# A change to a kernel

A Trainium2 kernel in raw Bass for eight cores. Each change is traced through the code before it is run; then its result is given, and at the end why.

## The inputs

From the reference program:

~~~python
kernel_name = 'mk_recurrent_d1_jaxref_1024_9c03bb'
def setup_inputs(seed: int = 0):
    np.random.seed(seed)
    _w = jnp.asarray
    def _L0_attn_setup():
        import jax, jax.numpy as jnp
        import numpy as np
        EMBED_DIM = 1024
        NUM_HEADS = 16
        HEAD_DIM = EMBED_DIM // NUM_HEADS
        BATCH = 2
        SEQ = 2048
        key = jax.random.key(seed)
        ks = jax.random.split(key, 9)
        f16 = jnp.float16
        def w(k):
            return (jax.random.normal(k, (EMBED_DIM, EMBED_DIM), dtype=jnp.float32) * 0.02).astype(f16)
        def b(k):
            return (jax.random.normal(k, (EMBED_DIM,), dtype=jnp.float32) * 0.02).astype(f16)
        hidden = (jax.random.normal(ks[0], (BATCH, SEQ, EMBED_DIM), dtype=jnp.float32) * 0.5).astype(f16)
        return {'hidden_states': hidden, 'wq': w(ks[1]), 'bq': b(ks[2]), 'wk': w(ks[3]), 'bk': b(ks[4]), 'wv': w(ks[5]), 'bv': b(ks[6]), 'wo': w(ks[7]), 'bo': b(ks[8])}
    _L0_attn_in = _L0_attn_setup()
    def _L0_ffn_setup():
        import jax, jax.numpy as jnp
        import numpy as np
        R = 64
        key = jax.random.key(seed)
        k1, k2, k3 = jax.random.split(key, 3)
        B, S, D_IN, D_OUT = (8, 4096, 1024, 1024)
        x = jax.random.normal(k1, (B, S, D_IN), dtype=jnp.float32)
        weight = jax.random.normal(k2, (D_OUT, D_IN), dtype=jnp.float32) * (1.0 / np.sqrt(D_IN))
        disha = jax.random.normal(k3, (R, D_OUT), dtype=jnp.float32) * 0.01
        return {'x': x, 'weight': weight, 'disha': disha}
    _L0_ffn_in = _L0_ffn_setup()
    _d = {
        "L0_attn_hidden_states": _L0_attn_in["hidden_states"],
        "L0_attn_wq": _L0_attn_in["wq"],
        "L0_attn_bq": _L0_attn_in["bq"],
        "L0_attn_wk": _L0_attn_in["wk"],
        "L0_attn_bk": _L0_attn_in["bk"],
        "L0_attn_wv": _L0_attn_in["wv"],
        "L0_attn_bv": _L0_attn_in["bv"],
        "L0_attn_wo": _L0_attn_in["wo"],
        "L0_attn_bo": _L0_attn_in["bo"],
        "L0_ffn_weight": _L0_ffn_in["weight"],
        "L0_ffn_disha": _L0_ffn_in["disha"],
    }
    _x0 = _d["L0_attn_hidden_states"]
    _d["L0_attn_hidden_states"] = jax.random.normal(jax.random.fold_in(jax.random.key(seed), 1), (8, 2048, 1024), dtype=_x0.dtype)
    del _x0
    return _d
~~~

## The kernel

This version passes the check below. Lines that stand in the diff are not repeated here, as marked.

~~~python
import numpy as np
import concourse.bass as bass
import concourse.mybir as mybir
from concourse.bass_utils import run_bass_kernel_spmd
from contextlib import ExitStack
F32 = mybir.dt.float32
F16 = mybir.dt.float16
AF = mybir.ActivationFunctionType
ALU = mybir.AluOpType
T, E, H, D = 2048, 1024, 16, 64
NP = 128
NTT = T // NP
# ... lines 13 to 19 stand in the diff
    out, u = [], 0
    for tc in range(NTC):
        for p in range(NPAIR):
            for sc in range(0, 4 * tc + 4, 2):
                out.append((tc, p, [(u + i, sc + i, max(0, sc + i - 4 * tc) * NP) for i in range(2)]))
                u += 2
# ... lines 26 to 58 stand in the diff
        return n
    def evict(n):
        kind = tiles[n][0]
        order.append(("EV", n) + tiles[n])
# ... lines 63 to 79 stand in the diff
        else:
            order.append(("MM", n, 0, ECH))
            advance(ECH * MM_US)
        evict(n)
    def ln(tt):
        order.append(("LNS", tt))
        later(2.5, "LNR", tt)
# ... lines 87 to 94 stand in the diff
    for tt in range(4):
        n = tile("T", tt)
        order.append(("T", n, tt))
        evict(n)
        if tt < 2:
            order += [("LNS", tt + 2), ("LNR", tt + 2)]
        if tt < 3:
            order.append(("LNA", tt + 1))
        for h in range(2):
# ... lines 104 to 110 stand in the diff
    def fill(q, count):
        done = 0
        while done < count and (q or cur[0] is not None):
            if cur[0] is None:
                w = q.pop(0)
# ... lines 116 to 127 stand in the diff
            advance((b - a) * MM_US)
            done += b - a
            cur[1] = b
            if b == ECH:
                evict(n)
                cur[0] = None
        return done
    lag = []
    def values(b):
        tc, p, units = bs[b]
        order.append(("PV", b))
# ... lines 139 to 154 stand in the diff
            if units[0][1] == 0:
                while p > 0 and any(w[0] in "KQ" and w[1:] == (tc, p) for w in q):
# ... lines 157 to 193 stand in the diff
    for i, n in enumerate(last):
        if i >= 6:
# ... lines 196 to 209 stand in the diff
    bqk_d = nc.dram_tensor("bqk", [NP, 2 * ECH], F16, kind="ExternalInput").ap()
    bv_d = nc.dram_tensor("bv", [1, E], F16, kind="ExternalInput").ap()
    bo_d = nc.dram_tensor("bo", [1, E], F16, kind="ExternalInput").ap()
    tri_d = nc.dram_tensor("tri", [NP, NP], F16, kind="ExternalInput").ap()
    eye_d = nc.dram_tensor("eye", [NP, NP], F16, kind="ExternalInput").ap()
    out_d = nc.dram_tensor("out", [T, E], F32, kind="ExternalOutput").ap()
    base = (nc.sbuf_base + 31) // 32 * 32
    top = nc.sbuf_top
    used = 0
    def at(name, shape, dtype, off=None):
        nonlocal used
        per = int(np.prod(shape[1:])) * mybir.dt.size(dtype)
        if off is None:
            off = used
            used += (per + 31) // 32 * 32
# ... lines 225 to 245 stand in the diff
    tmp = at("tmp", [NP, 512], F32, o_xn)
    tri = at("tri_sb", [NP, NP], F16)
    eye = at("eye_sb", [NP, NP], F16)
    o_bvo = used
    bvb = at("bvb", [NP, E], F16)
    bob = at("bob", [NP, E], F16, o_bvo)
    st6 = [at(f"st6_{i}", [NP, 12], F32) for i in range(2)]
    mv = [at(f"mv_{i}", [NP, 2], F32) for i in range(2)]
    lnv = [at(f"lnv_{i}", [NP, 1], F32) for i in range(2)]
    rstd = [at(f"rstd_{i}", [NP, 1], F32) for i in range(2)]
    neg2 = at("neg2", [NP, 1], F32)
# ... lines 257 to 266 stand in the diff
    masks = list(np.cumsum([1 if sc >= 4 * tc else 0 for _, tc, _, sc, _ in UNITS]))
    nth, seen = [], {}
    for t in TILES:
        nth.append(seen.get(t[0], 0))
        seen[t[0]] = nth[-1] + 1
    o_nth = {t[1:]: nth[n] for n, t in enumerate(TILES) if t[0] == "O"}
    tile_no = {t: n for n, t in enumerate(TILES)}
    def bank_of(n):
        k = n - (len(TILES) - 8)
        if k < 0 or k >= 6:
            return n % 2
        return (n % 2) if k < 2 else 2 + (k - 2)
    with ExitStack() as ctx:
        e = ctx.enter_context
        PSS = e(nc.psum_tensor("PSS", [NP, 4, 512], F32))
        PSO = e(nc.psum_tensor("PSO", [NP, 2, 512], F32))
        PSF = e(nc.psum_tensor("PSF", [NP, 2, 512], F32))
        sem = lambda n: e(nc.semaphore(n))
        s_eye, s_tri, s_bqk16, s_bv, s_bo, s_d2 = (sem(n) for n in ("s_eye", "s_tri", "s_bqk16", "s_bv", "s_bo", "s_d2"))
        s_wv = [sem(f"s_wv{i}") for i in range(2)]
        s_wo = sem("s_wo")
        s_wqk = [sem(f"s_wqk{i}") for i in range(3)]
        s_wt = [sem(f"s_wt{i}") for i in range(2)]
        s_xf = [sem(f"s_xf{i}") for i in range(4)]
# ... lines 291 to 326 stand in the diff
                if t[0] == "WQK":
                    c = t[1]
                    if c >= 3:
                        sp.wait_ge(s_tile, tile_no["Q", (c - 3) // 8, (c - 3) % 8] + 1)
                    sp.dma_start(out=wqk[c % 3][:], in_=wqk_d[c % 8].rearrange(
                        "p (a e o) -> p a e o", a=2, e=ECH)).then_inc(s_wqk[c % 3], 16)
                elif t[0] == "XL" and t[1] >= 4:
                    tt = t[1]
# ... lines 335 to 388 stand in the diff
            def bank_free(n):
                if n >= 2 and bank_of(n) < 2:
                    before = n - 2 if n < len(TILES) - 2 else n - 6
                    pe.wait_ge(s_ev[TILES[before][0]], nth[before] + 1)
            for t in ORDER:
                if t[0] == "T":
                    _, n, tt = t
                    pe.wait_ge(s_xn, tt + 1)
                    bank_free(n)
                    for j in range(ECH):
                        ins = pe.transpose(psT[n % 2][:, j * NP:(j + 1) * NP], xn[:, j * NP:(j + 1) * NP], eye[:])
                    ins.then_inc(s_tile, 1)
                elif t[0] == "MM":
                    _, n, a, b = t
                    kind, i, j = TILES[n]
                    if a == 0:
                        bank_free(n)
                        if kind == "V":
                            pe.wait_ge(s_ev["T"], i + 1)
                            pe.wait_ge(s_wv[j], 16)
                        elif kind in "KQ":
# ... lines 410 to 416 stand in the diff
                            if bank_of(n) >= 2:
                                pe.wait_ge(s_exp, len(UNITS))
                    elif kind == "O" and i >= 12:
# ... lines 420 to 426 stand in the diff
                            l, r = wqk[(8 * i + j) % 3][:, 1, ec, :], keys(i, ec)
                        elif kind == "G":
                            l, r = XG[:, i + 1, ec, :], Weff[:, ec, j * 512:(j + 1) * 512]
                        else:
                            l, r = QA[i // 4][:, ec, i % 4 * NP:(i % 4 + 1) * NP], wo[:, ec, j * 512:(j + 1) * 512]
                        ins = pe.matmul(ps(n), l, r, start=ec == 0, stop=ec == ECH - 1)
                    if b == ECH:
                        ins.then_inc(s_tile, 1)
                elif t[0] == "S":
                    tc, p, units = BS[t[1]]
                    if units[0][1] == 0:
                        pe.wait_ge(s_ev["K"], 8 * tc + p + 1)
                        pe.wait_ge(s_ev["Q"], 8 * tc + p + 1)
                    for i, (u, sc, off) in enumerate(units):
                        if u >= 2:
                            pe.wait_ge(s_exp, u - 1)
                        for h in range(2):
                            ins = pe.matmul(PSS[:, 2 * i + h, off:512],
                                            KT[64 * h:64 * h + 64, p, sc * NP:(sc + 1) * NP],
                                            QA[tc][64 * h:64 * h + 64, p, off:512], start=True, stop=True)
                        ins.then_inc(s_s, 1)
                elif t[0] == "PV":
                    tc, p, units = BS[t[1]]
                    for u, sc, off in units:
                        if sc >= 4 * tc:
                            pe.wait_ge(s_mask, int(masks[u]))
# ... lines 453 to 468 stand in the diff
                    if tt < 4:
                        x = xfirst[tt]
                        dve.wait_ge(s_xf[tt], 16)
                    else:
                        x = xin[tt % 2]
                        dve.wait_ge(s_x[tt % 2], 16 * (tt // 2 - 1))
                    if tt >= 2:
                        dve.wait_ge(s_mv, tt - 1)
                    dve.bn_stats(st6[tt % 2][:, 0:6], x[:, 0:512]).then_inc(s_st, 1)
                    dve.bn_stats(st6[tt % 2][:, 6:12], x[:, 512:1024]).then_inc(s_st, 1)
                    dve.wait_ge(s_st, 2 * tt + 2)
                    if tt >= 2:
                        dve.wait_ge(s_xn, tt - 1)
                    dve.bn_aggr(mv[tt % 2][:], st6[tt % 2][:]).then_inc(s_mv, 1)
                elif t[0] == "LNA":
                    tt = t[1]
                    dve.wait_ge(s_rstd, tt + 1)
                    if tt >= 1:
                        dve.wait_ge(s_tile, tile_no["T", tt - 1] + 1)
                    x = xfirst[tt] if tt < 4 else xin[tt % 2]
# ... lines 489 to 499 stand in the diff
                elif t[0] == "EV" and t[2] == "V":
# ... lines 501 to 510 stand in the diff
                elif t[0] == "EV" and t[2] in "KQ":
                    _, n, kind, tc, p = t
                    if kind == "K" and tc + p == 0:
                        dve.wait_ge(s_bqk16, 16)
                        dve.tensor_copy(bqk[:], bqk16[:]).then_inc(s_cst, 1)
                        dve.wait_ge(s_cst, 1)
                    dve.wait_ge(s_tile, n + 1)
                    if kind == "K":
                        dve.tensor_scalar(KT[:, p, tc * 512:(tc + 1) * 512], ps(n), bqk[:, p:p + 1], None,
# ... lines 520 to 560 stand in the diff
            act.preload_act_table_set(EXP_SET)
            act.wait_ge(s_cst0, 1)
            for t in ORDER:
                if t[0] == "LNR":
                    tt = t[1]
                    act.wait_ge(s_mv, tt + 1)
                    if tt >= 2:
                        act.wait_ge(s_xn, tt - 1)
                    act.activation(lnv[tt % 2][:], mv[tt % 2][:, 1:2], AF.Ln, bias=epsc[:]).then_inc(s_ln, 1)
                    act.wait_ge(s_ln, tt + 1)
                    act.activation(rstd[tt % 2][:], lnv[tt % 2][:], AF.Exp, scale=-0.5).then_inc(s_rstd, 1)
                elif t[0] == "SILU":
                    act.preload_act_table(AF.Silu)
                elif t[0] == "EXP":
                    act.preload_act_table_set(EXP_SET)
                elif t[0] == "EV" and t[2] == "G":
                    _, n, _, tt, h = t
# ... lines 578 to 595 stand in the diff
                    tc, p, units = BS[t[1]]
                    for u, sc, off in units:
                        if sc >= 4 * tc:
                            pool.wait_ge(s_exp, u + 1)
                            a = PT[u % 6][:, :, off:off + NP]
                            pool.tensor_tensor(a, a, tri2, ALU.mult).then_inc(s_mask, 1)
# ... lines 602 to 619 stand in the diff
    x = np.asarray(inputs["L0_attn_hidden_states"])
    wq = np.asarray(inputs["L0_attn_wq"])
    wk = np.asarray(inputs["L0_attn_wk"])
    wv = np.asarray(inputs["L0_attn_wv"])
    wo = np.asarray(inputs["L0_attn_wo"])
    bq = np.asarray(inputs["L0_attn_bq"])
    bk = np.asarray(inputs["L0_attn_bk"])
    bv = np.asarray(inputs["L0_attn_bv"])
    bo = np.asarray(inputs["L0_attn_bo"])
    w = np.asarray(inputs["L0_ffn_weight"])
    disha = np.asarray(inputs["L0_ffn_disha"])
    def by_pair(a):
        return a.reshape(NPAIR, NP, ECH, NP).transpose(0, 3, 2, 1)
    def by_row(a):
# ... lines 634 to 640 stand in the diff
        bv=np.ascontiguousarray(bv.reshape(1, E)),
        bo=np.ascontiguousarray(bo.reshape(1, E)),
        tri=np.triu(np.ones((NP, NP), dtype=f16)),
        eye=np.eye(NP, dtype=f16),
    )
    return [dict(x=np.ascontiguousarray(x[b]), **common) for b in range(8)]
def kernel(**inputs):
    in_maps = make_inputs(inputs)
    nc = build_program()
    res = run_bass_kernel_spmd(nc, in_maps, core_ids=list(range(8)))
    return np.stack([res.results[b]["out"] for b in range(8)], axis=0)
~~~

## The check

Each version is built for the chip and then run in the instruction-level simulator with its race detector on. The run must end, and the outputs must be finite and agree with the reference within bounds. A version can fail by a data race, a semaphore race, a deadlock, NaN or inf, wrong values, a read of memory that it has not written, or a refusal by the build. The simulator fills memory that was never written with NaN and refuses most reads of bytes that still belong to an earlier tile.

## Change 1, to the kernel above

~~~diff
--- before.py
+++ after.py
@@ -13,7 +13,6 @@
 ECH = E // NP
 NTC = 4
 NPAIR = H // 2
-VW = 130
 MM_US = 0.2155
 EXP_SET = "natural_log_exp_and_others"
 def batches():
@@ -26,33 +25,48 @@
     return out
 def fillers(tc):
     q = []
-    if tc < 3:
-        n = 4 * (tc + 1)
-        for p in range(1, NPAIR):
-            q += [("K", tc, p), ("Q", tc, p)]
+    n = 4 * (tc + 1)
+    for p in range(1, NPAIR):
+        q += [("K", tc, p), ("Q", tc, p)]
+        if tc < 3:
             if 2 <= p <= 5:
                 q.append(("T", n + p - 2))
             if p <= 4:
                 q.append(("LN", n + p - 1))
+        if tc == 0 and p >= 4:
+            q += [("WEFF", 2 * p - 8), ("WEFF", 2 * p - 7)]
+        if tc == 1 and p <= 4:
+            q += [("WEFF", 2 * p + 6), ("WEFF", 2 * p + 7)]
+        if (tc, p) in GATES:
+            q.append(("GB",) + GATES[tc, p])
+    if tc < 3:
         q += [("V", tt, h) for tt in range(n, n + 4) for h in range(2)]
         q += [("K", tc + 1, 0), ("Q", tc + 1, 0)]
+        if (tc, 8) in GATES:
+            q.append(("GB",) + GATES[tc, 8])
     else:
-        for p in range(1, NPAIR):
-            q += [("K", tc, p), ("Q", tc, p)]
+        q += [("GB", 14, 15), ("WO",), ("GAP", 40)]
         q += [("O", tt, h) for tt in range(12) for h in range(2)]
     return q
-GATES = {(1, 4): 0, (2, 4): 1, (3, 3): 2, (3, 6): 3}
+GATES = {(1, 5): (0, 1), (1, 8): (2, 3), (2, 2): (4, 5), (2, 5): (6, 7), (2, 8): (8, 9), (3, 3): (10, 11),
+         (3, 7): (12, 13)}
+WEIGHT = {"T": 2, "LN": 0, "WEFF": 0, "WO": 0, "GB": 4 * ECH}
+BOUNDARY = 16
+def weight(w):
+    return w[1] if w[0] == "GAP" else WEIGHT.get(w[0], ECH)
 def schedule():
     order, due, tiles = [], [], []
     now = [0.0]
     bs = batches()
     def later(us, *token):
         due.append((now[0] + us, len(due), token))
+    burst = [False]
     def advance(us):
         now[0] += us
         for d in sorted(x for x in due if x[0] <= now[0]):
-            due.remove(d)
-            order.append(d[2])
+            if not (burst[0] and d[2][0] in ("LNR", "LNA", "XL")):
+                due.remove(d)
+                order.append(d[2])
     def tile(kind, *which):
         n = len(tiles)
         tiles.append((kind,) + which)
@@ -63,17 +77,16 @@
         if kind == "Q" and tiles[n][1] * 8 + tiles[n][2] + 3 < 32:
             order.append(("WQK", tiles[n][1] * 8 + tiles[n][2] + 3))
         if kind == "V" and tiles[n][1:] == (NTT - 1, 1):
-            order.append(("WO",))
+            order.append(("BO",))
         if kind == "O":
-            later(2.0, "ST", tiles[n][1], tiles[n][2])
-    def start(n):
-        if tiles[n][0] == "O":
-            if tiles[n][2] == 0:
-                order.append(("XR", tiles[n][1]))
-            order.append(("XB", tiles[n][1], tiles[n][2]))
+            tt, h = tiles[n][1:]
+            later(2.5, "ST", tt, h)
+            if h == 1 and tt + 2 < 12:
+                later(2.5, "XR", tt + 2)
+            if (tt, h) == (3, 1):
+                order.append(("XF",))
     def whole(kind, *which):
         n = tile(kind, *which)
-        start(n)
         if kind == "T":
             order.append(("T", n) + which)
             advance(0.6)
@@ -87,8 +100,6 @@
         later(4.0, "LNA", tt)
         if tt + 2 < NTT:
             later(5.5, "XL", tt + 2)
-    for tt in range(4):
-        order.append(("XL", tt))
     for c in range(3):
         order.append(("WQK", c))
     order += [("LNS", 0), ("LNR", 0), ("LNS", 1), ("LNR", 1), ("LNA", 0)]
@@ -104,7 +115,7 @@
             whole("V", tt, h)
     for tt in (4, 5):
         order.append(("XL", tt))
-    order.append(("WEFF",))
+    order += [("WL", 0), ("WL", 1)]
     whole("K", 0, 0)
     whole("Q", 0, 0)
     cur = [None, 0]
@@ -116,12 +127,32 @@
                 if w[0] == "LN":
                     ln(w[1])
                     continue
+                if w[0] == "WEFF":
+                    order.append(w)
+                    if w[1] + 2 < 2 * ECH:
+                        order.append(("WL", w[1] + 2))
+                    continue
+                if w[0] == "WO":
+                    order.append(w)
+                    continue
+                if w[0] == "GAP":
+                    done += w[1]
+                    continue
                 if w[0] == "T":
                     whole(*w)
                     done += 2
                     continue
+                if w[0] == "GB":
+                    order.append(("SILU",))
+                    burst[0] = True
+                    for tt in w[1:]:
+                        for h in range(2):
+                            whole("G", tt, h)
+                    burst[0] = False
+                    order.append(("EXP",))
+                    done += 4 * ECH
+                    continue
                 cur[0], cur[1] = tile(*w), 0
-                start(cur[0])
             n, a = cur
             b = min(ECH, a + count - done)
             order.append(("MM", n, a, b))
@@ -139,16 +170,19 @@
         advance(sum(2 * (512 - off) for _, _, off in units) / 2400)
         if units[1][1] == 4 * tc + 3:
             k = tc * 8 + p
-            order.append(("OST", k))
+            order.append(("LNK", k))
             if k < 31:
-                later(5.0, "RCP", k)
-                later(8.0, "BC", k)
-                later(11.0, "NRM", k)
+                later(2.2, "NRM", k)
+            return True
+        return False
+    xb = [(tt, h) for tt in range(12, 16) for h in range(2)]
     for tc in range(NTC):
         q = fillers(tc)
-        total = sum({"T": 2, "LN": 0}.get(w[0], ECH) for w in q)
-        weight = sum(1024 - u[0][2] - u[1][2] for c, _, u in bs if c == tc)
+        total = sum(weight(w) for w in q)
+        columns = sum(1024 - u[0][2] - u[1][2] for c, _, u in bs if c == tc)
         seen = emitted = 0
+        if tc == 3:
+            order += [("XR", 0), ("XR", 1)]
         for b, (c, p, units) in enumerate(bs):
             if c != tc:
                 continue
@@ -157,37 +191,24 @@
                     emitted += fill(q, ECH)
                 if cur[0] is not None and tiles[cur[0]][0] in "KQ":
                     emitted += fill(q, ECH - cur[1])
-                if (tc, p) in GATES:
-                    if cur[0] is not None:
-                        emitted += fill(q, ECH - cur[1])
-                    g = GATES[tc, p]
-                    order.append(("SILU",))
-                    for tt in range(4 * g, 4 * g + 4):
-                        for h in range(2):
-                            whole("G", tt, h)
-                    order.append(("EXP",))
-            order.append(("S", b))
+            order += [("S", b), ("E", b, 0)]
             n = sum(512 - off for _, _, off in units)
             advance(n / 2400 + 0.2)
             lag.append(b)
-            if len(lag) > 2:
-                values(lag.pop(0))
+            end = len(lag) > 2 and values(lag.pop(0))
+            order.append(("E", b, 1))
+            if tc == 3 and p >= 6 and units[0][1] % 4 == 2 and xb:
+                order.append(("XB",) + xb.pop(0))
             seen += n
-            want = total * seen // weight - emitted
+            want = max(total * seen // columns - emitted, BOUNDARY if end else 0)
             if want > 0:
                 emitted += fill(q, want)
         emitted += fill(q, 10000)
     while lag:
         values(lag.pop(0))
     last = [tile("O", tt, h) for tt in range(12, 16) for h in range(2)]
-    order.append(("RCP", 31))
-    order.append(("BC", 31))
-    for n in last[:3]:
-        start(n)
     for n in last[:6]:
         order.append(("MM", n, 0, ECH - 1))
-        advance(7 * MM_US)
-    advance(100.0)
     order.append(("NRM", 31))
     for n in last[:6]:
         order.append(("MM", n, ECH - 1, ECH))
@@ -196,14 +217,14 @@
             order.append(("MM", n, 0, ECH))
         order.append(("EV", n) + tiles[n])
         order.append(("ST",) + tiles[n][1:])
-        if i + 3 < 8:
-            start(last[i + 3])
+    advance(100.0)
+    assert not due and not xb
     return order, tiles
 def build_program():
     nc = bass.Bass("TRN2", target_bir_lowering=False)
     x_d = nc.dram_tensor("x", [T, E], F16, kind="ExternalInput").ap()
     wqk_d = nc.dram_tensor("wqk", [NPAIR, NP, 2 * ECH * NP], F16, kind="ExternalInput").ap()
-    wv_d = nc.dram_tensor("wv", [NP, ECH, E], F16, kind="ExternalInput").ap()
+    wv_d = nc.dram_tensor("wv", [2, NP, ECH, 512], F16, kind="ExternalInput").ap()
     wo_d = nc.dram_tensor("wo", [NP, ECH, E], F16, kind="ExternalInput").ap()
     wT_d = nc.dram_tensor("wT", [E, E], F32, kind="ExternalInput").ap()
     disha_d = nc.dram_tensor("disha", [64, E], F32, kind="ExternalInput").ap()
@@ -225,21 +246,22 @@
         assert base + off + per <= top, (name, off, per, top - base)
         return nc.alloc_sbuf_tensor_at(name, shape, dtype, offset=base + off)
     KT = at("KT", [NP, ECH, T], F16)
-    Vp = at("Vp", [NP, NTT, NPAIR, VW], F16)
+    Vp = at("Vp", [NP, NTT, NPAIR, 192], F16)
     XG = at("XG", [NP, NTT + 1, ECH, NP], F16)
     o_QA = used
-    QA = [at(f"QA{i}", [NP, ECH, 512], F16) for i in range(NTC)]
+    QA = [at(f"QA{i}", [NP, ECH, 512], F16) for i in range(NTC - 1)]
+    o_weff = used
     Weff = at("Weff", [NP, ECH, E], F16)
-    o_wvo = used
-    wv = at("wv_sb", [NP, ECH, E], F16)
-    wo = at("wo_sb", [NP, ECH, E], F16, o_wvo)
+    o_wv = used
+    wv = at("wv_sb", [NP, 2, ECH, 512], F16)
+    wo = at("wo_sb", [NP, ECH, E], F16, o_weff)
+    QA.append(at("QA3", [NP, ECH, 512], F16, o_wv))
+    esb = [at(f"esb{i}", [NP, 512], F32, o_wv + 8192 + 2048 * i) for i in range(4)]
+    o_wqk = used
     wqk = [at(f"wqk{i}", [NP, 2, ECH, NP], F16) for i in range(3)]
     o_PT = used
     PT = [at(f"PT{i}", [NP, 2, 512], F16) for i in range(6)]
-    stage = [at(f"stage{i}", [NP, 2, 512], F16) for i in range(2)]
-    Rb = [at(f"Rb{i}", [NP, 512], F16) for i in range(2)]
-    o_esb = used
-    esb = [at(f"esb{i}", [NP, 512], F32) for i in range(3)]
+    Rb = [at(f"Rb{i}", [NP, 512], F32) for i in range(2)]
     xin = [at(f"xin{i}", [NP, E], F16) for i in range(2)]
     o_xn = used
     xn = at("xn", [NP, E], F16)
@@ -257,10 +279,12 @@
     epsc = at("epsc", [NP, 1], F32)
     bqk16 = at("bqk16", [NP, 2 * ECH], F16)
     bqk = at("bqk", [NP, 2 * ECH], F32)
-    lsp = [at(f"lsp{i}", [NP, 8], F16) for i in range(2)]
     xfirst = [at(f"xfirst{i}", [NP, E], F16, o_PT + 2048 * i) for i in range(4)]
-    wbuf = [at(f"wbuf{i}", [NP, E], F32, o_QA + 2 * 8192 + 4096 * i) for i in range(2)]
-    D2 = at("D2", [NP, E], F32, o_esb)
+    wbuf = [at(f"wbuf{i}", [NP, 512], F32, o_QA + 2 * 8192 + 2048 * i) for i in range(2)]
+    D2 = at("D2", [NP, E], F32, o_QA + 2 * 8192 + 4096)
+    xlast = [at(f"xlast{i}", [NP, E], F16, o_QA + 2048 * i) for i in range(4)]
+    elast = [at(f"elast{i}", [NP, 512], F32, o_wqk + 2048 * i) for i in range(6)]
+    tlast = [at(f"tlast{i}", [NP, 512], F32, o_PT + 2048 * i) for i in range(6)]
     ORDER, TILES = schedule()
     BS = batches()
     UNITS = [(u, tc, p, sc, off) for tc, p, units in BS for u, sc, off in units]
@@ -291,36 +315,34 @@
         s_x = [sem(f"s_x{i}") for i in range(2)]
         s_ones, s_cst, s_cst0, s_weff = sem("s_ones"), sem("s_cst"), sem("s_cst0"), sem("s_weff")
         s_st, s_mv, s_ln, s_rstd, s_xn = (sem(n) for n in ("s_st", "s_mv", "s_ln", "s_rstd", "s_xn"))
+        s_xl = sem("s_xl")
         s_tile = sem("s_tile")
         s_ev = {k: sem(f"s_ev{k}") for k in "TVKQGO"}
         s_s, s_exp, s_mask, s_pv = sem("s_s"), sem("s_exp"), sem("s_mask"), sem("s_pv")
-        s_ost, s_rcp, s_nrm = sem("s_ost"), sem("s_rcp"), sem("s_nrm")
-        s_lrow = [sem(f"s_lrow{i}") for i in range(2)]
-        s_rrow = [sem(f"s_rrow{i}") for i in range(2)]
-        s_rb = [sem(f"s_rb{i}") for i in range(2)]
-        s_bog, s_xb, s_add = sem("s_bog"), sem("s_xb"), sem("s_add")
-        s_out = [sem(f"s_out{i}") for i in range(3)]
+        s_lnl, s_rb, s_nrm = sem("s_lnl"), sem("s_rb"), sem("s_nrm")
+        s_mul, s_add, s_addp, s_bog, s_xb = (sem(n) for n in ("s_mul", "s_add", "s_addp", "s_bog", "s_xb"))
+        s_out = [sem(f"s_out{i}") for i in range(4)]
+        s_outlast = sem("s_outlast")
         block = e(nc.Block())
         def ps(n):
             b = bank_of(n)
             return PSF[:, b, :] if b < 2 else PSS[:, b - 2, :]
         psT = [PSF.ap().bitcast(F16)[:, i, :] for i in range(2)]
         tri2 = bass.AP(tri.ap().tensor, tri.ap().offset, [list(tri.ap().ap[0]), [0, 2], [1, NP]])
-        vones = Vp[:, :, :, 64:66].rearrange("p t q c -> p (t q) c")
-        def spread(row):
-            return bass.AP(row.tensor, row.offset, [list(row.ap[0]), [0, 64], [1, 512]])
+        def out_buffer(m):
+            return esb[m % 4] if m < 26 else elast[m - 26]
         def keys(tc, ec):
             return XG[:, 4 * tc + 1:4 * tc + 5, ec, :]
         @block.sync
         def sync_program(sp):
             sp.dma_start(out=xfirst[0][:], in_=x_d[0:NP, :]).then_inc(s_xf[0], 16)
             sp.dma_start(out=eye[:], in_=eye_d).then_inc(s_eye, 16)
-            for tt in range(1, 4):
+            for tt in range(1, 3):
                 sp.dma_start(out=xfirst[tt][:], in_=x_d[tt * NP:(tt + 1) * NP, :]).then_inc(s_xf[tt], 16)
-            for h in range(2):
-                sp.dma_start(out=wv[:, :, h * 512:(h + 1) * 512],
-                             in_=wv_d[:, :, h * 512:(h + 1) * 512]).then_inc(s_wv[h], 16)
+            sp.dma_start(out=wv[:, 0], in_=wv_d[0]).then_inc(s_wv[0], 16)
+            sp.dma_start(out=xfirst[3][:], in_=x_d[3 * NP:4 * NP, :]).then_inc(s_xf[3], 16)
             sp.dma_start(out=bvb[:], in_=bv_d.to_broadcast([NP, E])).then_inc(s_bv, 16)
+            sp.dma_start(out=wv[:, 1], in_=wv_d[1]).then_inc(s_wv[1], 16)
             sp.dma_start(out=bqk16[:], in_=bqk_d).then_inc(s_bqk16, 16)
             sp.dma_start(out=tri[:], in_=tri_d).then_inc(s_tri, 16)
             for t in ORDER:
@@ -335,54 +357,44 @@
                     if tt >= 6:
                         sp.wait_ge(s_xn, tt - 1)
                     sp.dma_start(out=xin[tt % 2][:], in_=x_d[tt * NP:(tt + 1) * NP, :]).then_inc(s_x[tt % 2], 16)
-                elif t[0] == "WEFF":
-                    sp.dma_start(out=D2[0:64, :], in_=disha_d).then_inc(s_d2, 16)
-                    sp.dma_start(out=D2[64:128, :], in_=disha_d).then_inc(s_d2, 16)
-                    for ec in range(ECH):
-                        if ec >= 2:
-                            sp.wait_ge(s_weff, ec - 1)
-                        sp.dma_start(out=wbuf[ec % 2][:], in_=wT_d[ec * NP:(ec + 1) * NP, :]).then_inc(s_wt[ec % 2], 16)
-                elif t[0] == "WO":
-                    sp.wait_ge(s_tile, tile_no["V", NTT - 1, 1] + 1)
-                    sp.dma_start(out=wo[:], in_=wo_d).then_inc(s_wo, 16)
+                elif t[0] == "WL":
+                    i, ec, h = t[1], t[1] // 2, t[1] % 2
+                    if i == 0:
+                        sp.dma_start(out=D2[0:64, :], in_=disha_d).then_inc(s_d2, 16)
+                        sp.dma_start(out=D2[64:128, :], in_=disha_d).then_inc(s_d2, 16)
+                    if i >= 2:
+                        sp.wait_ge(s_weff, i - 1)
+                    sp.dma_start(out=wbuf[h][:], in_=wT_d[ec * NP:(ec + 1) * NP, h * 512:(h + 1) * 512]).then_inc(
+                        s_wt[h], 16)
+                elif t[0] == "BO":
                     sp.wait_ge(s_ev["V"], 2 * NTT)
                     sp.dma_start(out=bob[:], in_=bo_d.to_broadcast([NP, E])).then_inc(s_bo, 16)
-                elif t[0] == "OST":
-                    k = t[1]
-                    sp.wait_ge(s_ost, k + 1)
-                    sp.dma_start(out=lsp[k % 2][0:64, :], in_=stage[k % 2][64:65, 0, :].rearrange(
-                        "o (a b) -> o a b", b=8)).then_inc(s_lrow[k % 2], 16)
-                    sp.dma_start(out=lsp[k % 2][64:128, :], in_=stage[k % 2][63:64, 1, :].rearrange(
-                        "o (a b) -> o a b", b=8)).then_inc(s_lrow[k % 2], 16)
-                elif t[0] == "RCP":
-                    k = t[1]
-                    sp.wait_ge(s_rcp, k + 1)
-                    for h in range(2):
-                        sp.dma_start(out=stage[k % 2][96 + h:97 + h, 0, :].rearrange("o (a b) -> o a b", b=8),
-                                     in_=lsp[k % 2][64 * h:64 * h + 64, :]).then_inc(s_rrow[k % 2], 16)
-                elif t[0] == "BC":
-                    k = t[1]
-                    sp.wait_ge(s_rrow[k % 2], 32 * (k // 2 + 1))
-                    if k >= 2:
-                        sp.wait_ge(s_nrm, k - 1)
-                    for h in range(2):
-                        sp.dma_start(out=Rb[k % 2][64 * h:64 * h + 64, :],
-                                     in_=spread(stage[k % 2][96 + h:97 + h, 0, :])).then_inc(s_rb[k % 2], 16)
+                elif t[0] == "WO":
+                    sp.wait_ge(s_tile, tile_no["G", NTT - 1, 1] + 1)
+                    sp.dma_start(out=wo[:], in_=wo_d).then_inc(s_wo, 16)
                 elif t[0] == "XR":
                     tt = t[1]
-                    if tt >= 2:
-                        sp.wait_ge(s_xb, o_nth[tt - 2, 1] + 1)
+                    if tt < 2:
+                        sp.wait_ge(s_xn, 15 + tt)
                     else:
-                        sp.wait_ge(s_xn, NTT)
+                        sp.wait_ge(s_add, 2 * tt - 2)
                     sp.dma_start(out=xin[tt % 2][:], in_=x_d[tt * NP:(tt + 1) * NP, :]).then_inc(s_x[tt % 2], 16)
+                elif t[0] == "XF":
+                    sp.wait_ge(s_tile, tile_no["O", 3, 1] + 1)
+                    for i in range(4):
+                        sp.dma_start(out=xlast[i][:], in_=x_d[(12 + i) * NP:(13 + i) * NP, :]).then_inc(s_xl, 16)
                 elif t[0] == "ST":
                     _, tt, h = t
                     m = o_nth[tt, h]
-                    sp.wait_ge(s_add, m + 1)
+                    if m >= 24 and m % 2 == 0:
+                        sp.wait_ge(s_addp, (m - 24) // 2 + 1)
+                    else:
+                        sp.wait_ge(s_add, m + 1 if m < 24 else 24 + (m - 24) // 2 + 1)
                     sp.dma_start(out=out_d[tt * NP:(tt + 1) * NP, h * 512:(h + 1) * 512],
-                                 in_=esb[m % 3][:]).then_inc(s_out[m % 3], 16)
-            for i in range(3):
-                sp.wait_ge(s_out[i], 16 * len(range(i, 32, 3)))
+                                 in_=out_buffer(m)[:]).then_inc(s_out[m % 4] if m < 26 else s_outlast, 16)
+            for i in range(4):
+                sp.wait_ge(s_out[i], 16 * len(range(i, 26, 4)))
+            sp.wait_ge(s_outlast, 16 * 6)
         @block.tensor
         def tensor_program(pe):
             pe.wait_ge(s_eye, 16)
@@ -410,7 +422,7 @@
                             pe.wait_ge(s_ev["T"], 4 * i + 4)
                             pe.wait_ge(s_wqk[(8 * i + j) % 3], 16 * ((8 * i + j) // 3 + 1))
                         elif kind == "G":
-                            pe.wait_ge(s_weff, ECH)
+                            pe.wait_ge(s_weff, 2 * ECH)
                         else:
                             pe.wait_ge(s_nrm, 8 * (i // 4) + 8 - (b < ECH and i >= 12))
                             pe.wait_ge(s_wo, 16)
@@ -420,7 +432,7 @@
                         pe.wait_ge(s_nrm, 32)
                     for ec in range(a, b):
                         if kind == "V":
-                            l, r = XG[:, i + 1, ec, :], wv[:, ec, j * 512:(j + 1) * 512]
+                            l, r = XG[:, i + 1, ec, :], wv[:, j, ec, :]
                         elif kind == "K":
                             l, r = wqk[(8 * i + j) % 3][:, 0, ec, :], keys(i, ec)
                         elif kind == "Q":
@@ -453,16 +465,17 @@
                         else:
                             pe.wait_ge(s_exp, u + 1)
                         if sc == 0 and u > 0:
-                            pe.wait_ge(s_ost, 8 * tc + p)
+                            pe.wait_ge(s_nrm, 8 * tc + p)
                         pe.wait_ge(s_ev["V"], 2 * sc + p // 4 + 1)
+                        if u == 0:
+                            pe.wait_ge(s_ones, 1)
                         first, last = sc == 0, sc == 4 * tc + 3
                         pe.matmul(PSO[:, 0, off:512], Vp[:, sc, p, 0:128], PT[u % 6][:, 0, off:512],
                                   start=first, stop=last)
-                        pe.matmul(PSO[:, 1, off:512], Vp[:, sc, p, 2:130], PT[u % 6][:, 1, off:512],
+                        pe.matmul(PSO[:, 1, off:512], Vp[:, sc, p, 64:192], PT[u % 6][:, 1, off:512],
                                   start=first, stop=last).then_inc(s_pv, 1)
         @block.vector
         def vector_program(dve):
-            dve.memset(vones, 1.0).then_inc(s_ones, 1)
             for t in ORDER:
                 if t[0] == "LNS":
                     tt = t[1]
@@ -489,11 +502,13 @@
                     dve.tensor_scalar(xn[:], x[:], mv[tt % 2][:, 0:1], rstd[tt % 2][:],
                                       ALU.subtract, ALU.mult).then_inc(s_xn, 1)
                 elif t[0] == "WEFF":
-                    dve.wait_ge(s_d2, 32)
-                    for ec in range(ECH):
-                        dve.wait_ge(s_wt[ec % 2], 16 * (ec // 2 + 1))
-                        dve.tensor_add(Weff[:, ec, :], wbuf[ec % 2][:], D2[:]).then_inc(s_weff, 1)
-                elif t[0] == "EV" and t[2] == "T":
+                    ec, h = t[1] // 2, t[1] % 2
+                    c = slice(h * 512, (h + 1) * 512)
+                    if t[1] == 0:
+                        dve.wait_ge(s_d2, 32)
+                    dve.wait_ge(s_wt[h], 16 * (ec + 1))
+                    dve.tensor_add(Weff[:, ec, c], wbuf[h][:], D2[:, c]).then_inc(s_weff, 1)
+                elif t[0] == "EV" and t[2] == "T" and t[3] >= 4:
                     _, n, _, tt = t
                     dve.wait_ge(s_tile, n + 1)
                     dve.tensor_copy(XG[:, tt + 1, :, :].rearrange("p a b -> p (a b)"), psT[n % 2]).then_inc(s_ev["T"], 1)
@@ -501,10 +516,9 @@
                     _, n, _, tt, h = t
                     if tt + h == 0:
                         dve.wait_ge(s_bv, 16)
-                        dve.wait_ge(s_ones, 1)
                     dve.wait_ge(s_tile, n + 1)
                     v = Vp[:, tt, 4 * h:4 * h + 4, :]
-                    v = bass.AP(v.tensor, v.offset, [list(v.ap[0]), [VW, 4], [66, 2], [1, 64]])
+                    v = bass.AP(v.tensor, v.offset, [list(v.ap[0]), [192, 4], [128, 2], [1, 64]])
                     dve.tensor_tensor(v, ps(n).rearrange("p (a b c) -> p a b c", a=4, b=2),
                                       bvb[:, h * 512:(h + 1) * 512].rearrange("p (a b c) -> p a b c", a=4, b=2),
                                       ALU.add).then_inc(s_ev["V"], 1)
@@ -520,41 +534,45 @@
                                           ALU.add).then_inc(s_ev["K"], 1)
                     else:
                         if tc == 2 and p == 0:
-                            dve.wait_ge(s_weff, ECH)
+                            dve.wait_ge(s_weff, 2 * ECH)
                         dve.tensor_scalar(QA[tc][:, p, :], ps(n), bqk[:, 8 + p:9 + p], None,
                                           ALU.add).then_inc(s_ev["Q"], 1)
                 elif t[0] == "EV" and t[2] == "O":
                     _, n, _, tt, h = t
                     m = nth[n]
+                    c = slice(h * 512, (h + 1) * 512)
+                    g = XG[:, tt, 4 * h:4 * h + 4, :].rearrange("p a b -> p (a b)")
                     dve.wait_ge(s_tile, n + 1)
-                    if m >= 1:
-                        dve.wait_ge(s_add, m)
                     dve.wait_ge(s_ev["G"], 2 * tt + h + 1)
-                    g = XG[:, tt, 4 * h:4 * h + 4, :].rearrange("p a b -> p (a b)")
-                    dve.tensor_tensor(tmp[:], ps(n), g, ALU.mult).then_inc(s_ev["O"], 1)
-                    dve.wait_ge(s_xb, m + 1)
-                    dve.wait_ge(s_ev["O"], m + 1)
-                    dve.tensor_tensor(esb[m % 3][:], esb[m % 3][:], tmp[:], ALU.add).then_inc(s_add, 1)
-                elif t[0] == "OST":
-                    k = t[1]
-                    tc, p = k // 8, k % 8
-                    dve.wait_ge(s_pv, sum(8 * (4 * c + 4) for c in range(tc)) + (p + 1) * (4 * tc + 4))
-                    if k >= 2:
-                        dve.wait_ge(s_nrm, k - 1)
-                    dve.tensor_copy(stage[k % 2][0:66, 0, :], PSO[0:66, 0, :])
-                    dve.tensor_copy(stage[k % 2][:, 1, :], PSO[:, 1, :]).then_inc(s_ost, 1)
-                elif t[0] == "RCP":
-                    k = t[1]
-                    dve.wait_ge(s_lrow[k % 2], 32 * (k // 2 + 1))
-                    with nc.allow_low_precision(reason="1/l in f16"):
-                        dve.reciprocal(lsp[k % 2][:], lsp[k % 2][:]).then_inc(s_rcp, 1)
+                    if m < 24:
+                        if m == 0:
+                            dve.wait_ge(s_bo, 16)
+                        else:
+                            dve.wait_ge(s_add, m)
+                        dve.tensor_tensor(tmp[:], ps(n), bob[:, c], ALU.add).then_inc(s_ev["O"], 1)
+                        dve.wait_ge(s_ev["O"], m + 1)
+                        dve.tensor_tensor(tmp[:], tmp[:], g, ALU.mult).then_inc(s_mul, 1)
+                        dve.wait_ge(s_mul, m + 1)
+                        dve.wait_ge(s_x[tt % 2], 16 * (6 + tt // 2 + 1))
+                        if m >= 4:
+                            dve.wait_ge(s_out[m % 4], 16 * (m // 4))
+                        dve.tensor_tensor(esb[m % 4][:], tmp[:], xin[tt % 2][:, c], ALU.add).then_inc(s_add, 1)
+                    else:
+                        if m == 30:
+                            dve.wait_ge(s_addp, 1)
+                            dve.wait_ge(s_add, 25)
+                        t_m = tlast[(m - 24) % 6]
+                        dve.tensor_tensor(t_m[:], ps(n), g, ALU.mult).then_inc(s_ev["O"], 1)
+                        if m % 2 == 1:
+                            dve.wait_ge(s_ev["O"], m + 1)
+                            dve.wait_ge(s_xb, m - 23)
+                            dve.tensor_tensor(out_buffer(m)[:], out_buffer(m)[:], t_m[:], ALU.add).then_inc(s_add, 1)
                 elif t[0] == "NRM":
                     k = t[1]
                     tc, p = k // 8, k % 8
-                    dve.wait_ge(s_rb[k % 2], 32 * (k // 2 + 1))
-                    dve.wait_ge(s_ost, k + 1)
-                    dve.tensor_tensor(QA[tc][0:64, p, :], stage[k % 2][0:64, 0, :], Rb[k % 2][0:64, :], ALU.mult)
-                    dve.tensor_tensor(QA[tc][64:128, p, :], stage[k % 2][64:128, 1, :], Rb[k % 2][64:128, :],
+                    dve.wait_ge(s_rb, k + 1)
+                    dve.tensor_tensor(QA[tc][0:64, p, :], PSO[0:64, 0, :], Rb[k % 2][0:64, :], ALU.mult)
+                    dve.tensor_tensor(QA[tc][64:128, p, :], PSO[64:128, 1, :], Rb[k % 2][64:128, :],
                                       ALU.mult).then_inc(s_nrm, 1)
         @block.scalar
         def scalar_program(act):
@@ -578,18 +596,35 @@
                     act.wait_ge(s_tile, n + 1)
                     g = XG[:, tt, 4 * h:4 * h + 4, :].rearrange("p a b -> p (a b)")
                     act.activation(g, ps(n), AF.Silu).then_inc(s_ev["G"], 1)
-                elif t[0] == "S":
+                elif t[0] == "EV" and t[2] == "T" and t[3] < 4:
+                    _, n, _, tt = t
+                    act.wait_ge(s_tile, n + 1)
+                    act.activation(XG[:, tt + 1, :, :].rearrange("p a b -> p (a b)"), psT[n % 2],
+                                   AF.Copy).then_inc(s_ev["T"], 1)
+                elif t[0] == "E":
                     tc, p, units = BS[t[1]]
-                    for i, (u, sc, off) in enumerate(units):
-                        act.wait_ge(s_s, u + 1)
-                        if u >= 6:
-                            act.wait_ge(s_pv, u - 5)
-                        act.activation(PT[u % 6][:, :, off:512], PSS[:, 2 * i:2 * i + 2, off:512],
-                                       AF.Exp, bias=neg2[:], scale=0.125).then_inc(s_exp, 1)
+                    u, sc, off = units[t[2]]
+                    act.wait_ge(s_s, u + 1)
+                    if u >= 6:
+                        act.wait_ge(s_pv, u - 5)
+                    act.activation(PT[u % 6][:, :, off:512], PSS[:, 2 * t[2]:2 * t[2] + 2, off:512],
+                                   AF.Exp, bias=neg2[:], scale=0.125).then_inc(s_exp, 1)
+                elif t[0] == "LNK":
+                    k = t[1]
+                    tc, p = k // 8, k % 8
+                    act.wait_ge(s_pv, sum(8 * (4 * c + 4) for c in range(tc)) + (p + 1) * (4 * tc + 4))
+                    if k >= 2:
+                        act.wait_ge(s_nrm, k - 1)
+                    R = Rb[k % 2]
+                    act.activation(R[0:64, :], PSO[64:128, 0, :], AF.Ln)
+                    act.activation(R[64:128, :], PSO[0:64, 1, :], AF.Ln).then_inc(s_lnl, 1)
+                    act.wait_ge(s_lnl, k + 1)
+                    act.activation(R[:], R[:], AF.Exp, scale=-1.0).then_inc(s_rb, 1)
         @block.gpsimd
         def gpsimd_program(pool):
             pool.memset(neg2[:], -2.0)
             pool.memset(epsc[:], 1e-5).then_inc(s_cst0, 1)
+            pool.memset(Vp[:, :, :, 64:128].rearrange("p t q c -> p (t q) c"), 1.0).then_inc(s_ones, 1)
             pool.wait_ge(s_tri, 16)
             for t in ORDER:
                 if t[0] == "S":
@@ -602,18 +637,26 @@
                 elif t[0] == "XB":
                     _, tt, h = t
                     m = o_nth[tt, h]
-                    if m == 0:
+                    c = slice(h * 512, (h + 1) * 512)
+                    if m == 24:
                         pool.wait_ge(s_bo, 16)
-                        pool.wait_ge(s_weff, ECH)
-                    if m >= 3:
-                        pool.wait_ge(s_out[m % 3], 16 * (m // 3))
+                        pool.wait_ge(s_xl, 64)
+                        pool.wait_ge(s_tile, tile_no["Q", 3, 7] + 1)
+                    if m < 26:
+                        pool.wait_ge(s_out[m % 4], 16 * (m // 4))
                     pool.wait_ge(s_ev["G"], 2 * tt + h + 1)
                     g = XG[:, tt, 4 * h:4 * h + 4, :].rearrange("p a b -> p (a b)")
-                    pool.tensor_tensor(esb[m % 3][:], bob[:, h * 512:(h + 1) * 512], g, ALU.mult).then_inc(s_bog, 1)
-                    pool.wait_ge(s_bog, m + 1)
-                    pool.wait_ge(s_x[tt % 2], 16 * (6 + tt // 2 + 1))
-                    pool.tensor_tensor(esb[m % 3][:], esb[m % 3][:], xin[tt % 2][:, h * 512:(h + 1) * 512],
+                    pool.tensor_tensor(out_buffer(m)[:], bob[:, c], g, ALU.mult).then_inc(s_bog, 1)
+                    pool.wait_ge(s_bog, m - 23)
+                    pool.tensor_tensor(out_buffer(m)[:], out_buffer(m)[:], xlast[tt - 12][:, c],
                                        ALU.add).then_inc(s_xb, 1)
+                elif t[0] == "EV" and t[2] == "O":
+                    _, n, _, tt, h = t
+                    m = nth[n]
+                    if m >= 24 and m % 2 == 0:
+                        pool.wait_ge(s_ev["O"], m + 1)
+                        pool.tensor_tensor(out_buffer(m)[:], out_buffer(m)[:], tlast[(m - 24) % 6][:],
+                                           ALU.add).then_inc(s_addp, 1)
     return nc
 def make_inputs(inputs):
     f16 = np.float16
@@ -634,7 +677,7 @@
         return np.ascontiguousarray(a.reshape(E, ECH, NP).transpose(2, 1, 0))
     common = dict(
         wqk=np.ascontiguousarray(np.stack([by_pair(wk), by_pair(wq)], axis=2)).reshape(NPAIR, NP, 2 * ECH * NP),
-        wv=by_row(wv), wo=by_row(wo),
+        wv=np.ascontiguousarray(by_row(wv).reshape(NP, ECH, 2, 512).transpose(2, 0, 1, 3)), wo=by_row(wo),
         wT=np.ascontiguousarray(w.T.astype(np.float32)),
         disha=np.ascontiguousarray(disha.astype(np.float32)),
         bqk=np.ascontiguousarray(np.concatenate([bk.reshape(ECH, NP).T, bq.reshape(ECH, NP).T], axis=1)),
~~~

### Trace

1. Hunks in order.
- Constants: `VW` goes.
- `fillers`, `GATES`, `WEIGHT`, `BOUNDARY`: gates become `GB` fillers; `WEFF`, `WO` and `GAP` become queue items.
- `advance`: holds back LNR, LNA and XL in a burst. `evict`: ST, XR and XF are emitted from O tiles; `start` goes.
- `values`: LNK and NRM replace OST, RCP, BC and NRM. Main loop: `E` tokens, and `XB` tokens in the last chunk.
- Allocation: Vp 192 wide; QA3 and esb over wv, wo over Weff; xlast, elast and tlast alias QA0, wqk and PT.
- Semaphores: s_lnl, s_rb, s_mul, s_addp, s_xl and s_outlast are new; s_out has four entries.
- SP: WL, BO, WO, XR, XF, ST. PE: `s_weff` 16, wv index, PV slices, s_nrm wait.
- DVE: WEFF halves, O evictions, NRM from PSUM. ACT: T copies, E, LNK. Pool: ones memset, XB for m>=24, adds for even m. Host: wv layout.

2. Space. Bytes per partition: KT 32768, Vp 16*8*192*2 = 49152, XG 34816, three QA 24576, Weff 16384, wv 16384, wqk 12288, PT 12288, Rb 4096, xin 4096, xn 2048, tri and eye 512, bvb 2048, small ones 480. The sum is 211936. The same sum before is 212512 (Vp 33280, QA 32768, stage 4096, Rb 2048, esb 6144, lsp 64). The new layout is smaller, so space closes.

3. Softmax denominator. Vp holds head 0 at 0:64, ones at 64:128, head 1 at 128:192. `Vp[:, sc, p, 0:128]` gives V in rows 0-63 and l in rows 64-127 of bank 0; `64:192` gives l in rows 0-63 and V in rows 64-127 of bank 1. LNK reads `PSO[64:128, 0, :]` into R[0:64] and `PSO[0:64, 1, :]` into R[64:128], then takes exp(-ln l). Each half meets its own head in NRM. NRM has one PSUM input per instruction, which the Trainium skill's PSUM page permits. Ones are written by the Pool memset and `pe.wait_ge(s_ones, 1)` precedes the first PV. Next-pair PV waits `s_nrm` >= 8*tc+p, so PSO is not overwritten early. Closed.

4. Is Weff complete before the first gate? WEFF 0-7 come at tc 0, p 4-7; 8-15 at tc 1, p 1-4; the first GB follows p=5. WL(i) waits `s_weff` >= i-1, which is WEFF i-2 done, the previous user of wbuf[h]. PE waits 2*ECH = 16. Closed.

5. Gates overwrite XG slot tt, which held tile tt-1. GB(8,9) touches tiles 7 and 8 after all K and Q of tc 2. GB(12,13) touches tiles 11 and 12 after K,Q(3,7). Eviction waits `s_tile` of a later PE tile, so reads precede it. QA3 over wv is first written by Q(3,0), queued after V(15,1). wo waits for G(15,1). All close.

6. Does NRM reach the DVE queue before evictions of tiles that PE runs after the next pair's PV? NRM is due 2.2 us after LNK; while that many fillers remain, the fill after a pair's end is at least 16 matmuls, 3.4 us, and those tiles precede the next PV. Where fillers remain, this closes.

7. The XB tokens sit in the Pool queue among the mask work. Their place: `tc == 3 and p >= 6 and units[0][1] % 4 == 2`, so sc = 2, 6, 10, 14 for p = 6 and 7: eight tokens, which empties `xb`. The first, (12, 0), is m = 24 and follows S of p=6, sc=2. Its waits: s_bo, `s_xl` 64, s_tile of Q(3,7), then `if m < 26: pool.wait_ge(s_out[m % 4], 16 * (m // 4))`, which is s_out[0] >= 96, then s_ev["G"] >= 25. Can all of these come before Pool is needed again?

8. Filler positions in tc 3: K and Q for p 1-7 weigh 14*8 = 112; three GBs 96; GAP 40; O 24*8 = 192. Total 440. Columns per pair: six batches of 1024, then 896, then 384, which is 7424; eight pairs give 59392. When XB m=24 is appended, `seen` is 6*7424 + 1024 = 45568, so the target is 440*45568//59392 = 337. Q(3,7) ends at 144, G(13,1) at 176, G(15,1) at 208, and O(3,1), on which XF waits, at 312. These waits can be met: s_xl, s_tile and s_ev["G"] close.

9. Remaining wait: s_out[0] >= 96 needs six stores of 16 each. s_out[0] is incremented by ST for m = 0, 4, 8, 12, 16, 20 and 24. The store for m=24 waits s_addp, which depends on this XB's own tile path, so the sixth store must be m=20, O(10,0). That is the 21st O tile and it ends at 248 + 21*8 = 416.

10. What does PE do before position 416? The diagonal batches of p=6 are sc=12 and sc=14. With `len(lag) > 2`, PV of sc=12 is emitted when p=7, sc=0 is appended. Before that, `seen` is 7*7424 = 51968 and the target is 385. Could fills run ahead to 416? The `BOUNDARY` fill gives 16 where about 7.6 is normal, and later wants shrink by that excess, since `want` subtracts `emitted`. GB and GAP overshoots lie below 248 and are absorbed. The forced K/Q fills are done by 144. So 416 is not reached; O(10,0) follows PV of p=6, sc=12 in the PE queue.

11. That PV has `if sc >= 4 * tc: pe.wait_ge(s_mask, int(masks[u]))`. The mask is raised by Pool's `pool.tensor_tensor(a, a, tri2, ALU.mult).then_inc(s_mask, 1)` in the S token of p=6, sc=12, which stands behind XB m=24 in Pool's program. The cycle is: Pool waits s_out[0] >= 96; that needs SP's store of m=20; that needs DVE's s_add 21; DVE needs s_tile of O(10,0); PE reaches that only after the PV that waits for Pool. Nothing else increments s_mask, and s_out[0] has only the ST stores. Each engine's program is followed in order, so timing cannot break it.

12. The remaining places, briefly. elast over wqk is guarded by the Q(3,7) wait; tlast over PT comes after the last O tiles, behind s_nrm 32; xlast over QA0 waits for O(3,1). `s_out` of 26 entries in four classes matches `range(i, 26, 4)`. No earlier certain fault stands.

13. Forecast: the build has no refusal in the printed lines and the run goes well through the first three chunks. In the last chunk, at pair 6, Pool stops in XB m=24 and PE stops in PV of sc=12, with DVE, ACT and SP behind them. This holds on every schedule, so a hang is the first failure.

Verdict before the run: it deadlocks (chance of passing: 4 in 100).

### Result

The version deadlocked.

~~~text
DeadlockException: Deadlock detected!
simulate(): machine quiescent with 5 timeline(s) still parked — deadlock:
  Core 0: PE waits for PL, PL waits for SP, SP waits for DVE, DVE waits for PE.
  Core 0: PE is stuck at I-4280 (EventSemaphore, just before kernel.py:473): s_mask (Sem139) is 120 and must be >= 121. PL I-6929 (TensorTensor, kernel.py:636) would add 1, but comes 15 instructions after I-6914, where PL is stuck; 7 more instructions would add to it.
  Core 0: PL is stuck at I-6914 (EventSemaphore, just before kernel.py:649): s_out0 (Sem149) is 80 and must be >= 96. SP I-313 (DMACopy, kernel.py:393) would add 16, but comes 11 instructions after I-302, where SP is stuck; 1 more instruction would add to it.
  Core 0: SP is stuck at I-302 (EventSemaphore, just before kernel.py:393): s_add (Sem145) is 17 and must be >= 18. DVE I-5246 (TensorTensor, kernel.py:559) would add 1, but comes 9 instructions after I-5237, where DVE is stuck; 10 more instructions would add to it.
  Core 0: DVE is stuck at I-5237 (EventSemaphore, just before kernel.py:552): s_tile (Sem130) is 161 and must be >= 162. PE I-4294 (Matmult, kernel.py:444) would add 1, but comes 14 instructions after I-4280, where PE is stuck; 14 more instructions would add to it.
  Core 0: ACT is stuck at I-6611 (EventSemaphore, just before kernel.py:610): s_s (Sem137) is 306 and must be >= 307. PE I-4297 (Matmult, kernel.py:456) would add 1, but comes 17 instructions after I-4280, where PE is stuck; 13 more instructions would add to it.
~~~

## Trying a fix

Steps 9 to 11 found it: Pool, short of `s_out0` 96 at 80, holds back `s_mask` 121, and PE, DVE and SP close the ring. Tiles 24 and 25 need buffers free by then: gate slots 0 and 1 of `XG`, after `s_add` 4.

~~~diff
--- before.py
+++ after.py
@@ -248,4 +248,5 @@
     KT = at("KT", [NP, ECH, T], F16)
     Vp = at("Vp", [NP, NTT, NPAIR, 192], F16)
+    o_xg = used
     XG = at("XG", [NP, NTT + 1, ECH, NP], F16)
     o_QA = used
@@ -284,5 +285,5 @@
     D2 = at("D2", [NP, E], F32, o_QA + 2 * 8192 + 4096)
     xlast = [at(f"xlast{i}", [NP, E], F16, o_QA + 2048 * i) for i in range(4)]
-    elast = [at(f"elast{i}", [NP, 512], F32, o_wqk + 2048 * i) for i in range(6)]
+    elast = [at(f"elast{i}", [NP, 512], F32, o_xg + 2048 * i if i < 2 else o_wqk + 2048 * (i - 2)) for i in range(8)]
     tlast = [at(f"tlast{i}", [NP, 512], F32, o_PT + 2048 * i) for i in range(6)]
     ORDER, TILES = schedule()
@@ -331,5 +332,5 @@
         tri2 = bass.AP(tri.ap().tensor, tri.ap().offset, [list(tri.ap().ap[0]), [0, 2], [1, NP]])
         def out_buffer(m):
-            return esb[m % 4] if m < 26 else elast[m - 26]
+            return esb[m % 4] if m < 24 else elast[m - 24]
         def keys(tc, ec):
             return XG[:, 4 * tc + 1:4 * tc + 5, ec, :]
@@ -392,8 +393,8 @@
                         sp.wait_ge(s_add, m + 1 if m < 24 else 24 + (m - 24) // 2 + 1)
                     sp.dma_start(out=out_d[tt * NP:(tt + 1) * NP, h * 512:(h + 1) * 512],
-                                 in_=out_buffer(m)[:]).then_inc(s_out[m % 4] if m < 26 else s_outlast, 16)
+                                 in_=out_buffer(m)[:]).then_inc(s_out[m % 4] if m < 24 else s_outlast, 16)
             for i in range(4):
-                sp.wait_ge(s_out[i], 16 * len(range(i, 26, 4)))
-            sp.wait_ge(s_outlast, 16 * 6)
+                sp.wait_ge(s_out[i], 16 * len(range(i, 24, 4)))
+            sp.wait_ge(s_outlast, 16 * 8)
         @block.tensor
         def tensor_program(pe):
@@ -643,6 +644,5 @@
                         pool.wait_ge(s_xl, 64)
                         pool.wait_ge(s_tile, tile_no["Q", 3, 7] + 1)
-                    if m < 26:
-                        pool.wait_ge(s_out[m % 4], 16 * (m // 4))
+                        pool.wait_ge(s_add, 4)
                     pool.wait_ge(s_ev["G"], 2 * tt + h + 1)
                     g = XG[:, tt, 4 * h:4 * h + 4, :].rearrange("p a b -> p (a b)")
~~~

Pool no longer waits for a late store: `s_add` 4 follows O(1,1), which ends at filler position 280, before 337, and it orders the last reads of both 2048-byte slots ahead of Pool's writes. Six stores per `s_out` entry and eight on `s_outlast` make 32. The tail, which the hang hid, is the main risk: `tlast` reuse and the split adds between Pool and DVE. Their waits appear complete, so a pass is likely. Chance of passing: 84 in 100.

The patched version passed the check.

The run confirms that the cycle is gone and the tail's waits suffice; the patched version was not run on a chip. The patch cures the fault and leaves every token of the schedule in its place. `pool.wait_ge(s_add, 4)` adds no order: O(3,1), behind `s_xl` 64, already implies it. No run tested each hunk alone. Emitting all eight `XB` tokens, in their order, after the O fills could also serve, though no run tried it; moving only tiles 24 and 25 would not, since `pool.wait_ge(s_bog, m - 23)` counts the eight in order.

## Why change 1 failed

The deciding rule is in the code: each engine runs its program in order, so a wait must not need work that waits on a later instruction of the same engine. The kernel above also waited on `s_out`, but emitted XB with its own O tile, or for the last eight after every S and PV token, for store m-3, whose tile came earlier. The same cycle would hang a chip.

The trace in hindsight. Steps 9 to 11 decided it and hold. Recounted, 440, 59392, 337, 385 and 416 stand. SP and DVE stood at m = 17, whose tile ends at 392: links before the m = 20 that step 11 names. Step 1 lists s_rb as new, where the kernel above already had a pair of that name, now a single semaphore. Step 2's sums, 211936 and 212512, also recount. Of step 12's aliases the xlast load had landed at the hang, since Pool was past its `s_xl` wait; elast and tlast were first reached in the patched version, which passed with two elast buffers added in XG for tiles 24 and 25 and the six over wqk left in place.

To carry over. When work with a buffer-reuse wait is moved earlier in one engine's program, find which store meets that wait, place its producing tile in the schedule, and check that no producer before it needs something this engine emits later.
